# Ordering of register-valued semaphore waits in the attention, routing and combine phases of a hand-synchronised AdaLN block with attention and top-2 experts

A Trainium2 kernel in raw Bass, reviewed for correctness before it was run.

## The reference

~~~python
import numpy as np
import jax
import jax.numpy as jnp
def _softmax(x, axis=-1):
    return jax.nn.softmax(x, axis=axis)
def _gelu(x):
    return jax.nn.gelu(x, approximate=True)
def _silu(x):
    return jax.nn.silu(x)
def _sigmoid(x):
    return jax.nn.sigmoid(x)
def _layernorm(x, axis=-1, eps=1e-05):
    m = jnp.mean(x, axis=axis, keepdims=True)
    v = jnp.var(x, axis=axis, keepdims=True)
    return (x - m) / jnp.sqrt(v + eps)
def _scatter_add(tgt, idx, src, axis=0):
    return tgt.at[idx].add(src)
def _segment_sum(src, seg, n):
    return jax.ops.segment_sum(src, seg, n)
kernel_name = 'mk_adaln_d1_jaxref_r4_23281b'
def setup_inputs(seed: int=0):
    np.random.seed(seed)
    _w = jnp.asarray
    def _L0_attn_setup():
        import jax, jax.numpy as jnp
        import numpy as np
        B, T, C = (64, 64, 256)
        N_HEAD, HEAD_SIZE, KV_RANK = (16, 64, 128)
        BLOCK_SIZE = 64
        key = jax.random.key(seed)
        ks = jax.random.split(key, 5)
        HD = N_HEAD * HEAD_SIZE
        def init(k, shape):
            fan_in = shape[0]
            bound = 1.0 / np.sqrt(fan_in)
            return jax.random.uniform(k, shape, jnp.float32, -bound, bound)
        return {'x': jax.random.normal(ks[0], (B, T, C), jnp.float32), 'w_kv_down': init(ks[1], (C, KV_RANK)), 'w_kv_up': init(ks[2], (KV_RANK, 2 * HD)), 'w_q': init(ks[3], (C, HD)), 'w_out': init(ks[4], (HD, C))}
    _L0_attn_in = _L0_attn_setup()
    def _L0_ffn_setup():
        import jax, jax.numpy as jnp
        import numpy as np
        E, K, D, F = (8, 2, 256, 1024)
        EPS = 1e-06
        B, S = (2, 256)
        key = jax.random.key(seed)
        ks = jax.random.split(key, 6)
        s_in = 1.0 / np.sqrt(D)
        s_mid = 1.0 / np.sqrt(F)
        return {'x': jax.random.normal(ks[0], (B, S, D), dtype=jnp.float32), 'Wg': jax.random.normal(ks[1], (D, E), dtype=jnp.float32) * s_in, 'gamma': jnp.ones((E, D), dtype=jnp.float32), 'beta': jnp.zeros((E, D), dtype=jnp.float32), 'W1': jax.random.normal(ks[2], (E, D, F), dtype=jnp.float32) * s_in, 'b1': jnp.zeros((E, F), dtype=jnp.float32), 'W2': jax.random.normal(ks[3], (E, F, D), dtype=jnp.float32) * s_mid, 'b2': jnp.zeros((E, D), dtype=jnp.float32)}
    _L0_ffn_in = _L0_ffn_setup()
    _L0_c = _w((lambda *s: np.random.randn(*s).astype(np.float32) * 0.05)(4, 256))
    _L0_wmod = _w((lambda *s: np.random.randn(*s).astype(np.float32) * 0.05)(256, 6 * 256) * 256 ** (-0.5))
    _d = {'L0_attn_x': _L0_attn_in['x'], 'L0_attn_w_kv_down': _L0_attn_in['w_kv_down'], 'L0_attn_w_kv_up': _L0_attn_in['w_kv_up'], 'L0_attn_w_q': _L0_attn_in['w_q'], 'L0_attn_w_out': _L0_attn_in['w_out'], 'L0_ffn_Wg': _L0_ffn_in['Wg'], 'L0_ffn_gamma': _L0_ffn_in['gamma'], 'L0_ffn_beta': _L0_ffn_in['beta'], 'L0_ffn_W1': _L0_ffn_in['W1'], 'L0_ffn_b1': _L0_ffn_in['b1'], 'L0_ffn_W2': _L0_ffn_in['W2'], 'L0_ffn_b2': _L0_ffn_in['b2'], 'L0_c': _L0_c, 'L0_wmod': _L0_wmod}
    _x0 = _d['L0_attn_x']
    _d['L0_attn_x'] = jax.random.normal(jax.random.fold_in(jax.random.key(seed), 1), (4, 1024, 256), dtype=_x0.dtype)
    del _x0
    return _d
def reference(L0_attn_x, L0_attn_w_kv_down, L0_attn_w_kv_up, L0_attn_w_q, L0_attn_w_out, L0_ffn_Wg, L0_ffn_gamma, L0_ffn_beta, L0_ffn_W1, L0_ffn_b1, L0_ffn_W2, L0_ffn_b2, L0_c, L0_wmod):
    def _L0_attn_ref(x, w_kv_down, w_kv_up, w_q, w_out):
        import jax, jax.numpy as jnp
        import numpy as np
        B, T, C = (64, 64, 256)
        N_HEAD, HEAD_SIZE, KV_RANK = (16, 64, 128)
        BLOCK_SIZE = 64
        Bx, Tx, Cx = x.shape
        HD = N_HEAD * HEAD_SIZE
        latent_kv = x @ w_kv_down
        kv = latent_kv @ w_kv_up
        k, v = (kv[..., :HD], kv[..., HD:])
        k = k.reshape(Bx, Tx, N_HEAD, HEAD_SIZE)
        v = v.reshape(Bx, Tx, N_HEAD, HEAD_SIZE)
        q = (x @ w_q).reshape(Bx, Tx, N_HEAD, HEAD_SIZE)
        scale = HEAD_SIZE ** (-0.5)
        att = jnp.einsum('bqhd,bkhd->bhqk', q, k) * scale
        causal = jnp.tril(jnp.ones((Tx, Tx), dtype=bool))
        att = jnp.where(causal, att, -jnp.inf)
        att = jax.nn.softmax(att, axis=-1)
        y = jnp.einsum('bhqk,bkhd->bqhd', att, v)
        y = y.reshape(Bx, Tx, HD)
        return y @ w_out
    def _L0_ffn_ref(x, Wg, gamma, beta, W1, b1, W2, b2):
        import jax, jax.numpy as jnp
        import numpy as np
        E, K, D, F = (8, 2, 256, 1024)
        EPS = 1e-06
        B, S = (2, 256)
        orig_shape = x.shape
        xf = x.reshape(-1, orig_shape[-1])
        scores = xf @ Wg
        w, idx = jax.lax.top_k(scores, K)
        w = jax.nn.softmax(w, axis=-1)
        mu = jnp.mean(xf, axis=-1, keepdims=True)
        var = jnp.var(xf, axis=-1, keepdims=True)
        xhat = (xf - mu) * jax.lax.rsqrt(var + EPS)
        normed = xhat[None, :, :] * gamma[:, None, :] + beta[:, None, :]
        h = jax.nn.relu(jnp.einsum('end,edf->enf', normed, W1) + b1[:, None, :])
        out = jnp.einsum('enf,efd->end', h, W2) + b2[:, None, :] + xf[None, :, :]
        cw = jnp.sum(w[..., None] * jax.nn.one_hot(idx, E, dtype=w.dtype), axis=1)
        y = jnp.einsum('ne,end->nd', cw, out)
        return y.reshape(orig_shape)
    x = L0_attn_x
    mod = (_silu(L0_c) @ L0_wmod).reshape(L0_c.shape[0], 6, 1, -1)
    sa, ca, ga, sb, cb, gb = (mod[:, 0], mod[:, 1], mod[:, 2], mod[:, 3], mod[:, 4], mod[:, 5])
    ga = (2 * (ga >= 0) - 1) * jnp.maximum(jnp.abs(ga), 0.25)
    gb = (2 * (gb >= 0) - 1) * jnp.maximum(jnp.abs(gb), 0.25)
    h = _layernorm(x, axis=-1) * (1 + ca) + sa
    x = x + ga * _L0_attn_ref(h, L0_attn_w_kv_down, L0_attn_w_kv_up, L0_attn_w_q, L0_attn_w_out)
    h = _layernorm(x, axis=-1) * (1 + cb) + sb
    x = x + gb * _L0_ffn_ref(h, L0_ffn_Wg, L0_ffn_gamma, L0_ffn_beta, L0_ffn_W1, L0_ffn_b1, L0_ffn_W2, L0_ffn_b2)
    return x
_drawn_inputs = setup_inputs
def setup_inputs(seed=0):
    import zlib
    import numpy as np
    out = dict(_drawn_inputs(seed))
    spreads = {'L0_ffn_gamma': (1.0, 0.6),
     'L0_ffn_beta': (0.0, 2.0),
     'L0_ffn_b1': (0.0, 2.0),
     'L0_ffn_b2': (0.0, 2.0)}
    factors = {'L0_attn_w_kv_down': 8.0,
     'L0_attn_w_kv_up': 8.0,
     'L0_attn_w_q': 8.0,
     'L0_attn_w_out': 8.0,
     'L0_ffn_Wg': 6.883,
     'L0_ffn_W1': 8.0,
     'L0_ffn_W2': 6.395}
    for name, (base, spread) in spreads.items():
        noise = np.random.default_rng([zlib.crc32(name.encode()), seed]).standard_normal(out[name].shape)
        drawn = base * np.exp(spread * noise) if base else spread * noise
        out[name] = jnp.asarray(drawn.astype(out[name].dtype))
    for name, factor in factors.items():
        out[name] = (out[name] * factor).astype(out[name].dtype)
    return out
~~~

## The kernel before

This version failed with a data race:

~~~text
RaceCondition: Single-core race (core 0)
WRITE(f_spot_p) without proper synchronization with prior op WRITE(f_spot_p) which is Pool instruction #214, but this WRITE is only synchronized with Pool instructions through #197.
Prior Instruction I-7193 :  PL Memset wait:S[f_res_done]>=R[Pool_tmp_7190] out=[dt.float32@f_spot_p_set:[[1, 128], [1, 1]]] mode=Const constant=0 
Current Instruction I-7222 :  PL Memset wait:S[f_res_done]>=R[Pool_tmp_7185] out=[dt.float32@f_spot_p_set:[[1, 128], [1, 1]]] mode=Const constant=0 
~~~

Parts that the change does not touch are left out, as marked.

~~~python
from contextlib import ExitStack
import concourse.bass as bass
from concourse import mybir
ALU = mybir.AluOpType
ACT = mybir.ActivationFunctionType
AX_X = mybir.AxisListType.X
F32 = mybir.dt.float32
F32R = mybir.dt.float32r
BF16 = mybir.dt.bfloat16
I32 = mybir.dt.int32
U32 = mybir.dt.uint32
ds = bass.ds
P = 128
B, T, C = 4, 1024, 256
H, D = 16, 64
HD = H * D
R = 128
E, TOP, F = 8, 2, 1024
N = B * T
TILES = N // P
G = 4
GROUPS = TILES // G
GB = T // (G * P)
KC = C // P
FC = F // P
QT = T // P
PAIRS = H // 2
NP = B * PAIRS
SCALE = float(D) ** -0.5
EPS_LN = 1e-5
EPS_FFN = 1e-6
MASKED = -1e30
REGION = N + P
ET = (N * TOP) // P + E
ETP = ET
CH = 2 * E * KC + E * FC + B * KC
DMA = 16
def need(eng, sem, value):
    if isinstance(value, int) and value <= 0:
        return
    eng.wait_ge(sem, value)
def held(eng, sem, value, spot):
    need(eng, sem, value)
    if not isinstance(value, int):
# ... lines 45 to 71 left out
def block_kernel(nc, x, wkd, wku, wq, wo, wg, gamma, beta, w1, b1, w2, b2, c, wmod, out):
    top = ExitStack()
    with top:
        def sb(name, shape, dt=F32, ctx=top):
            return ctx.enter_context(nc.sbuf_tensor(name, shape, dt))
        def ps(name, cols, ctx):
            return ctx.enter_context(nc.psum_tensor(name, [P, cols], F32))
        def sem(name):
            return top.enter_context(nc.semaphore(name))
        xf = x.rearrange("b t c -> (b t) c")
        outf = out.rearrange("b t c -> (b t) c")
        def dram(name, shape):
            return nc.dram_tensor(name, shape, F32, kind="Internal").ap()
# ... lines 85 to 136 left out
def setup(nc, sb, ps, sem, v):
    with ExitStack() as mem:
# ... lines 139 to 164 left out
        with nc.Block() as block:
# ... lines 166 to 181 left out
            def _(pool):
# ... lines 183 to 186 left out
                pool.memset(v["zeros"][:, :], 0.0).then_inc(s_const, 1)
                pool.memset(v["mhalf"][:, :], -0.5).then_inc(s_const, 1)
                pool.memset(v["tri8"][:, :, :], 1.0).then_inc(s_const, 1)
                pool.memset(v["counts"][:, :], 0.0).then_inc(s_const, 1)
# ... lines 191 to 229 left out
            def _(dve):
# ... lines 231 to 233 left out
                dve.wait_ge(s_exp, 1)
                dve.wait_ge(s_link, link.inc(dve.tensor_scalar(dT[:, :], eT[:, :], 1.0, None, ALU.add)))
                dve.wait_ge(s_link, link.inc(dve.reciprocal(qT[:, :], dT[:, :])))
                dve.tensor_tensor(silu[:, :, :].rearrange("p b k -> p (b k)"), cT, qT[:, :], ALU.mult).then_inc(s_silu, 1)
# ... lines 238 to 243 left out
                link.k += 1
                dve.tensor_scalar(cols[:, KC * B:], p_cols[:, KC * B:2 * KC * B], 1.0, None, ALU.add).then_inc(s_link, 1)
                link.k += 1
                dve.wait_ge(s_rows, 1)
                dve.wait_ge(s_link, link.inc(dve.tensor_copy(rows[:, :], p_rows[0:B, :])))
                for n, w in enumerate((2, 5)):
# ... lines 250 to 254 left out
                    dve.wait_ge(s_link, link.inc(dve.scalar_tensor_tensor(
                        out=g, in0=sgn[:, n, :], scalar=-1.0, in1=mag2[:, n, :], op0=ALU.add, op1=ALU.mult)))
                g = rows[:, 4 * C:5 * C]
                dve.tensor_scalar(g, g, 1.0, None, ALU.add).then_inc(s_rowsdone, 1)
def before(nc, sb, ps, sem, xf, wkd, wku, v_d, hT, latT, ident, mhalf, mod_cols):
    with ExitStack() as mem:
        xt = sb("b_x", [P, G, C], ctx=mem)
# ... lines 262 to 265 left out
        rstd = sb("b_rstd", [P, G], ctx=mem)
        spot = sb("b_spot", [P, 1], ctx=mem)
        w_kd = sb("b_wkd", [P, KC, R], ctx=mem)
        w_v = sb("b_wv", [R, HD], ctx=mem)
# ... lines 270 to 289 left out
        with nc.Block() as block:
# ... lines 291 to 311 left out
            def _(pool):
                def body(g):
                    pool.wait_ge(var_ready, g + 1)
                    pool.tensor_tensor(rstd[:, :], ve[:, :], mhalf[:, :], ALU.pow).then_inc(rstd_ready, 1)
                rounds(pool, body, GROUPS)
            @block.vector
            def _(dve):
                def body(g):
                    done = Tally(stats, g, 2 * G)
                    dve.wait_ge(x_in, DMA * (g + 1))
                    for j in range(G):
                        at = done.inc(dve.bn_stats(st[:, j, :], xt[:, j, :]))
                    held(dve, stats, at, spot[:, :])
                    for j in range(G):
                        at = done.inc(dve.bn_aggr(mv[:, j, :], st[:, j, :]))
                    dve.wait_ge(stats, at)
                    dve.tensor_scalar(ve[:, :], mv[:, :, 1], EPS_LN, None, ALU.add).then_inc(var_ready, 1)
                    dve.wait_ge(rstd_ready, g + 1)
                    need(dve, xT_done, g)
# ... lines 331 to 375 left out
                        act.activation(hT[:, k, ds(g * (G * P), G * P)], p_x[:, k * 512:(k + 1) * 512], ACT.Identity,
                                       scale=mod_cols[:, 1, k, ds(b, 1)], bias=mod_cols[:, 0, k, ds(b, 1)]).then_inc(h_done, 1)
                    act.wait_ge(lat_copied, g + 1)
                    act.copy(latT[:, ds(g * (G * P), G * P)], lat[:, :]).then_inc(latT_done, 1)
                    for j in range(G):
                        k = j % 2
                        act.wait_ge(v_done, G * g + j + 1)
                        need(act, v_out[k], DMA * (2 * g + j // 2))
                        act.copy(vt[:, k, 512:HD], p_v[k][:, 512:HD]).then_inc(v_hi, 1)
                rounds(act, body, GROUPS)
UNITS = 2 * QT
BLOCKS = [u // 2 + 1 for u in range(UNITS)]
ROUNDS = [(n + 3) // 4 for n in BLOCKS]
FIRST_ROUND = [sum(ROUNDS[:u]) for u in range(UNITS + 1)]
NR = FIRST_ROUND[UNITS]
PROJECT_AT = (3, 6, 9, 12)
def attend(nc, sb, ps, sem, wq, wku, v_d, y_d, hT, latT, ident, causal):
    with ExitStack() as mem:
        q_s = [sb(f"a_q{k}", [P, 2, T], F32R, ctx=mem) for k in range(2)]
        k_a = [sb(f"a_ka{k}", [P, 2, T], F32R, ctx=mem) for k in range(2)]
        k_b = [sb(f"a_kb{k}", [P, 2, T], F32R, ctx=mem) for k in range(2)]
        high = sb("a_high", [P, 2, T], F32R, ctx=mem)
        low = sb("a_low", [P, 2, T], F32R, ctx=mem)
        w_q = sb("a_wq", [P, 2, KC, P], ctx=mem)
        w_k = sb("a_wk", [R, 2, P], ctx=mem)
        vals = sb("a_v", [P, 2, QT, P], ctx=mem)
        prob = sb("a_p", [P, 4, T], ctx=mem)
        scor = sb("a_s", [P, 2, T], ctx=mem)
        probT = sb("a_pT", [P, 2, 2, QT, P], ctx=mem)
        yT = sb("a_yT", [P, 2, T], ctx=mem)
        nmax = sb("a_nmax", [P, 2, UNITS], ctx=mem)
        rsum = sb("a_rsum", [P, 2, UNITS], ctx=mem)
        rinv = sb("a_rinv", [P, 2, UNITS], ctx=mem)
        p_s = [ps(f"a_ps{k}", T, mem) for k in range(2)]
        p_t = [ps(f"a_pt{k}", 512, mem) for k in range(2)]
        p_y = ps("a_py", 512, mem)
        p_p = ps("a_pp", 512, mem)
        w_ready = [sem(f"a_w_ready{k}") for k in range(2)]
        v_ready = [sem(f"a_v_ready{k}") for k in range(2)]
        qk_ready = [sem(f"a_qk_ready{k}") for k in range(2)]
        y_out = [sem(f"a_y_out{k}") for k in range(2)]
        projected = sem("a_projected")
        high_done = sem("a_high_done")
        low_done = sem("a_low_done")
        s_done = sem("a_s_done")
        max_done = sem("a_max_done")
        exp_done = sem("a_exp_done")
        inv_done = sem("a_inv_done")
        norm_done = sem("a_norm_done")
        t_done = sem("a_t_done")
        pT_ready = sem("a_pT_ready")
        pv_done = sem("a_pv_done")
        y_copied = sem("a_y_copied")
        QK = 12 * DMA
        def both(eng, body):
            body(0, 0)
            body(1, 1)
            with eng.Fori(1, NP // 2 - 1) as m:
                body(2 * m, 0)
                body(2 * m + 1, 1)
            body(NP - 2, 0)
            body(NP - 1, 1)
        def half(n, k):
            return n // 2 if isinstance(n, int) else (n - k) // 2
        def column(n):
            return (n // PAIRS) * T
        with nc.Block() as block:
# ... lines 443 to 493 left out
            def _(pe):
# ... lines 495 to 506 left out
                def score(n, k, u):
                    i, h = u // 2, u % 2
                    if u == 0:
                        pe.wait_ge(qk_ready[k], QK * (half(n, k) + 1))
                    need(pe, max_done, UNITS * n + u - 1)
                    for at, w in chunks(i):
                        for part, keys in enumerate((k_a[k], k_b[k])):
                            mm = pe.matmul(p_s[h][:, at:at + w], q_s[k][:, h, i * P:(i + 1) * P],
                                           keys[:, h, at:at + w], start=(part == 0), stop=(part == 1))
                    mm.then_inc(s_done, 1)
                def turn(n, u):
                    pe.wait_ge(norm_done, UNITS * n + u + 1)
                    for r in range(ROUNDS[u]):
                        at = FIRST_ROUND[u] + r
# ... lines 521 to 536 left out
                def body(n, k):
                    first = isinstance(n, int) and n == 0
                    last = isinstance(n, int) and n == NP - 1
                    for u in range(UNITS):
                        score(n, k, u)
                        if u >= 2:
                            turn(n, u - 2)
                        elif not first:
                            turn(n - 1, UNITS + u - 2)
                        if u % 2 == 0:
                            if u >= 4:
# ... lines 548 to 554 left out
                both(pe, body)
                turn(NP - 1, UNITS - 2)
                values(NP - 1, 1, QT - 2)
                turn(NP - 1, UNITS - 1)
                values(NP - 1, 1, QT - 1)
            @block.scalar
            def _(act):
# ... lines 562 to 566 left out
                def exponent(n, k, u):
                    w = BLOCKS[u] * P
                    act.wait_ge(max_done, UNITS * n + u + 1)
                    need(act, t_done, NR * n + FIRST_ROUND[u - 3] if u >= 4 else NR * (n - 1) + FIRST_ROUND[UNITS + u - 3])
                    act.activation(prob[:, u % 4, 0:w], scor[:, u % 2, 0:w], ACT.Exp, scale=-1.0,
                                   bias=nmax[:, k, u:u + 1], accum_out=rsum[:, k, u:u + 1]).then_inc(exp_done, 1)
# ... lines 573 to 577 left out
                        if r == 0:
                            need(act, pv_done, QT * n + i - 1)
                        blocks = min(4, BLOCKS[u] - 4 * r)
                        act.copy(probT[:, i % 2, h, 4 * r:4 * r + blocks, :].rearrange("p j c -> p (j c)"),
                                 p_t[at % 2][:, 0:blocks * P]).then_inc(pT_ready, 1)
                def body(n, k):
                    first = isinstance(n, int) and n == 0
                    last = isinstance(n, int) and n == NP - 1
                    for u in range(UNITS):
                        exponent(n, k, u)
                        if u >= 2:
                            take(n, u - 2)
                        elif not first:
                            take(n - 1, UNITS + u - 2)
                        if u in PROJECT_AT and not last:
                            if u == PROJECT_AT[0]:
                                act.wait_ge(qk_ready[k], QK * (half(n, k) + 1))
                            part_high(n + 1, PROJECT_AT.index(u))
                for r in range(4):
                    part_high(0, r)
                both(act, body)
                take(NP - 1, UNITS - 2)
                take(NP - 1, UNITS - 1)
            @block.vector
            def _(dve):
                def part_low(n, r):
                    dve.wait_ge(high_done, 4 * n + r + 1)
                    col = slice((r % 2) * 512, (r % 2 + 1) * 512)
                    dve.tensor_tensor(low[:, r // 2, col], p_p[:, :], high[:, r // 2, col].bitcast(F32),
                                      ALU.subtract).then_inc(low_done, 1)
                def maximum(n, k, u):
                    i, h = u // 2, u % 2
                    w = BLOCKS[u] * P
                    dve.wait_ge(s_done, UNITS * n + u + 1)
                    dve.tensor_tensor_reduce(out=scor[:, h, 0:w], in0=p_s[h][:, 0:w],
                                             in1=causal[:, T - w:T], scale=-SCALE, scalar=3e38,
                                             op0=ALU.add, op1=ALU.min,
                                             accum_out=nmax[:, k, u:u + 1]).then_inc(max_done, 1)
                def normalise(n, k, u):
                    w = BLOCKS[u] * P
                    dve.wait_ge(exp_done, UNITS * n + u + 1)
                    dve.reciprocal(rinv[:, k, u:u + 1], rsum[:, k, u:u + 1]).then_inc(inv_done, 1)
                    dve.wait_ge(inv_done, UNITS * n + u + 1)
                    dve.tensor_scalar(prob[:, u % 4, 0:w], prob[:, u % 4, 0:w], rinv[:, k, u:u + 1], None,
                                      ALU.mult).then_inc(norm_done, 1)
                def result(n, k, i):
                    dve.wait_ge(pv_done, QT * n + i + 1)
                    if i == 0:
                        need(dve, y_out[k], DMA * half(n, k))
                    dve.tensor_copy(yT[:, k, i * P:(i + 1) * P], p_y[:, 0:P]).then_inc(y_copied, 1)
                def body(n, k):
                    first = isinstance(n, int) and n == 0
                    last = isinstance(n, int) and n == NP - 1
                    for u in range(UNITS):
                        maximum(n, k, u)
                        if u >= 1:
                            normalise(n, k, u - 1)
                        elif not first:
                            normalise(n - 1, 1 - k, UNITS - 1)
                        if u % 2 == 0:
                            if u >= 4:
                                result(n, k, u // 2 - 2)
                            elif not first:
                                result(n - 1, 1 - k, QT + u // 2 - 2)
                        if u in PROJECT_AT and not last:
                            if u == PROJECT_AT[0]:
                                dve.wait_ge(qk_ready[k], QK * (half(n, k) + 1))
# ... lines 645 to 647 left out
                both(dve, body)
                normalise(NP - 1, 1, UNITS - 1)
                result(NP - 1, 1, QT - 2)
                result(NP - 1, 1, QT - 1)
def after(nc, sb, ps, sem, xf, y_d, wo, wg, w1, w2, w_all, w_in, x1_d, h2_d, rows_d, ident, mhalf,
          before_me, ones_bf, iota_e, base_e, mod_bc, counts, best, chosen, place):
    with ExitStack() as mem:
        spot = sb("c_spot", [P, 1], ctx=mem)
        spot_p = sb("c_spot_p", [P, 1], ctx=mem)
        w_o = sb("c_wo", [P, PAIRS, C], ctx=mem)
        w_g = sb("c_wg", [P, KC, E], ctx=mem)
# ... lines 659 to 694 left out
        h2_out = sem("c_h2_out")
        xh_done = sem("c_xh_done")
        hT_done = sem("c_hT_done")
        hT_copied = sem("c_hT_copied")
# ... lines 699 to 703 left out
        LINKS = 42
        with nc.Block() as block:
            @block.sync
            def _(sp):
                sp.dma_start(w_o[:, :, :], wo.rearrange("(a p) n -> p a n", p=P)).then_inc(c_w, DMA)
                sp.dma_start(w_g[:, :, :], wg.rearrange("(k p) n -> p k n", p=P)).then_inc(c_w, DMA)
                def load(g):
                    b, half = g // GB, g % GB
                    need(sp, o_done, g)
                    sp.dma_start(y_t[:, :, :], y_d[ds(b * PAIRS, PAIRS), :, ds(half * (G * P), G * P)]
                                 .rearrange("a p t -> p a t")).then_inc(y_in, DMA)
                    need(sp, x1_done, g)
                    sp.dma_start(xt[:, :, :], xf[ds(g * (G * P), G * P), :].rearrange("(j p) c -> p j c", p=P)).then_inc(x_in, DMA)
                def store(g):
                    sp.wait_ge(x1_done, g + 1)
                    sp.dma_start(x1_d[ds(g * (G * P), G * P), :].rearrange("(j p) c -> p j c", p=P), x1[:, :, :]).then_inc(x1_out, DMA)
                    sp.wait_ge(h2_done, g + 1)
                    sp.dma_start(h2_d[ds(g * (G * P), G * P), :].rearrange("(j p) c -> p j c", p=P), h2[:, :, :]).then_inc(h2_out, DMA)
                load(0)
                for e in range(E):
                    sp.dma_start(w_all[:, e, 0:KC * F].rearrange("p (k f) -> p k f", k=KC),
                                 w1[e].rearrange("(k p) f -> p k f", p=P)).then_inc(w_in, DMA)
                    sp.dma_start(w_all[:, e, KC * F:].rearrange("p (k c) -> p k c", k=FC),
                                 w2[e].rearrange("(k p) c -> p k c", p=P)).then_inc(w_in, DMA)
                with sp.Fori(0, GROUPS - 1) as g:
                    load(g + 1)
                    store(g)
                store(GROUPS - 1)
                sp.wait_ge(x1_out, DMA * GROUPS)
                sp.wait_ge(h2_out, DMA * GROUPS)
            @block.gpsimd
            def _(pool):
                def body(g):
                    for n in range(2):
                        pool.wait_ge(var_ready, 2 * g + n + 1)
                        pool.tensor_tensor(rstd[:, n, :], ve[:, n, :], mhalf[:, :], ALU.pow).then_inc(rstd_ready, 1)
                    pool.wait_ge(pos_done, g + 1)
                    held(pool, xh_done, g + 1, spot_p[:, :])
                    for j in range(G):
                        for t in range(TOP):
                            a = j * TOP + t
                            pool.indirect_dma_start(rows_d[:, :], bass.IndirectOffsetOnAxis(ap=posu[:, a:a + 1], axis=0),
                                                    xh[:, j, :], None).then_inc(sent, DMA)
                rounds(pool, body, GROUPS)
                pool.wait_ge(sent, DMA * TOP * TILES)
            @block.tensor
            def _(pe):
                pe.wait_ge(c_w, 2 * DMA)
                def body(g):
                    pe.wait_ge(y_in, DMA * (g + 1))
                    need(pe, x1_done, g)
                    for j in range(G):
                        for a in range(PAIRS):
                            mm = pe.matmul(p_o[:, j * C:(j + 1) * C], y_t[:, a, j * P:(j + 1) * P], w_o[:, a, :],
                                           start=(a == 0), stop=(a == PAIRS - 1))
                    mm.then_inc(o_done, 1)
                    pe.wait_ge(h2_done, g + 1)
                    need(pe, hT_copied, g * KC)
                    for j in range(G):
                        for k in range(KC):
                            mm = pe.transpose(p_x[:, k * 512 + j * P:k * 512 + (j + 1) * P],
                                              h2[:, j, k * P:(k + 1) * P], ident[:, :])
                    mm.then_inc(hT_done, 1)
                    pe.wait_ge(hT_copied, g * KC + KC)
                    for j in range(G):
                        for k in range(KC):
                            mm = pe.matmul(p_r[:, j * E:(j + 1) * E], h2T[:, k, j * P:(j + 1) * P], w_g[:, k, :],
                                           start=(k == 0), stop=(k == KC - 1))
                    mm.then_inc(r_done, 1)
                    pe.wait_ge(mark_done, g + 1)
                    for j in range(G):
# ... lines 775 to 789 left out
            def _(dve):
                def body(g):
# ... lines 792 to 795 left out
                    def all_tiles(make, before_plain=True):
# ... lines 797 to 800 left out
                        else:
                            held(dve, chain, at, spot[:, :])
                    def rows_of(w):
                        return over(mod_bc[:, ds(b, 1), w, :].rearrange("p a c -> p (a c)"), 1, G)
                    def two(w):
                        return over(mod_bc[:, ds(b, 1), w, :].rearrange("p a c -> p (a c)"), 1, 2)
                    def norm_stats(n, src, eps):
                        all_tiles(lambda j: dve.bn_stats(st[:, n, j, :], src[:, j, :]), False)
                        all_tiles(lambda j: dve.bn_aggr(mv[:, n, j, :], st[:, n, j, :]))
                        dve.tensor_scalar(ve[:, n, :], mv[:, n, :, 1], eps, None, ALU.add).then_inc(var_ready, 1)
                        dve.wait_ge(rstd_ready, 2 * g + n + 1)
                    dve.wait_ge(o_done, g + 1)
                    dve.wait_ge(x_in, DMA * (g + 1))
                    need(dve, x1_out, DMA * g)
                    for i in range(2):
                        link(dve.tensor_tensor(xn[:, 2 * i:2 * i + 2, :], p_o[:, i * 512:(i + 1) * 512].rearrange("p (j c) -> p j c", c=C),
                                               two(0), ALU.mult))
                    dve.tensor_tensor(x1[:, :, :], xn[:, :, :], xt[:, :, :], ALU.add).then_inc(x1_done, 1)
                    dve.wait_ge(x1_done, g + 1)
                    norm_stats(0, x1, EPS_LN)
# ... lines 821 to 823 left out
                    link(dve.tensor_tensor(xn[:, :, :], xn[:, :, :], rows_of(2), ALU.mult))
                    dve.tensor_tensor(h2[:, :, :], xn[:, :, :], rows_of(1), ALU.add).then_inc(h2_done, 1)
                    dve.wait_ge(h2_done, g + 1)
                    norm_stats(1, h2, EPS_FFN)
                    need(dve, sent, DMA * TOP * G * g)
                    for j in range(G):
                        ins = dve.tensor_scalar(xh[:, j, :], h2[:, j, :], mv[:, 1, j, 0:1], rstd[:, 1, j:j + 1],
                                                ALU.subtract, ALU.mult)
                    ins.then_inc(xh_done, 1)
                    dve.wait_ge(r_done, g + 1)
                    held(dve, chain, links.inc(dve.tensor_copy(sc[:, :, :], p_r[:, 0:G * E].rearrange("p (j e) -> p j e", e=E))),
                         spot[:, :])
                    all_tiles(lambda j: dve.max(m8[:, j, :], sc[:, j, :]), False)
                    all_tiles(lambda j: dve.max_index(i8[:, j, :], m8[:, j, :], sc[:, j, :]))
# ... lines 838 to 841 left out
                    links.inc(dve.tensor_copy(chosen[:, ds(g * G, G), :, :], one[:, :, :, :]))
                    dve.tensor_tensor(mark[:, :, :], one[:, :, 0, :], one[:, :, 1, :], ALU.add).then_inc(mark_done, 1)
                    dve.wait_ge(mark_done, g + 1)
                    link(dve.reduce_sum(msum[:, :], mark[:, :, :].rearrange("p j e -> p e j"), AX_X))
                    dve.wait_ge(rank_done, g + 1)
                    links.inc(dve.tensor_tensor(counts[:, :], counts[:, :], msum[:, :], ALU.add))
                    link(dve.tensor_tensor(rank[:, :, :], p_k[:, 0:G * E].rearrange("p (j e) -> p j e", e=E),
                                           over(base_e, 1, G), ALU.add))
                    link(dve.tensor_tensor(prod[:, :, :, :], one[:, :, :, :], over(rank[:, :, :], 2, TOP), ALU.mult))
                    link(dve.reduce_sum(pos[:, :, :], prod[:, :, :, :], AX_X))
# ... lines 852 to 855 left out
def plan(nc, sb, ps, sem, rows_d, ones_bf, counts, zeros, base_e, part, iota_t, steps, tri8,
         best, chosen, place, gate, plan_e, plan_r, gather_at):
    with ExitStack() as mem:
        cnt = sb("d_cnt", [P, E], ctx=mem)
# ... lines 860 to 887 left out
        with nc.Block() as block:
# ... lines 889 to 903 left out
            def _(dve):
# ... lines 905 to 909 left out
                link(dve.tensor_copy(cnt[:, :], p_n[:, 0:E]))
                link(dve.tensor_tensor(pad[:, :], cnt[:, :], base_e, ALU.add))
                dve.tensor_scalar(padu[:, :], pad[:, :], part, None, ALU.add).then_inc(pad_done, 1)
                link(dve.tensor_tensor(more[:, :, :], over(cnt[:, :], 2, 32), over(steps, 1, E), ALU.is_gt))
                link(dve.reduce_sum(tl[:, :], more[:, :, :], AX_X))
                link(dve.tensor_tensor(sel[:, :, :], tri8[:, :, :], over(tl[:, :], 1, E), ALU.mult))
                link(dve.reduce_sum(end[:, :], sel[:, :, :], AX_X))
                link(dve.tensor_tensor(start[:, :], end[:, :], tl[:, :], ALU.subtract))
                link(dve.tensor_scalar(lim[:, 0:1], end[:, E - 1:E], -1.0, None, ALU.add))
                link(dve.tensor_tensor(lim[:, 1:2], lim[:, 0:1], start[:, E - 1:E], ALU.max))
                link(dve.tensor_scalar(jc[:, :], iota_t, lim[:, 1:2], None, ALU.min))
# ... lines 921 to 926 left out
                link(dve.scalar_tensor_tensor(out=rl[:, :], in0=ex[:, :], scalar=float(REGION), in1=rw[:, :],
                                              op0=ALU.mult, op1=ALU.add))
                link(dve.tensor_copy(plan_e[:, :], ex[:, :]))
                link(dve.tensor_copy(plan_r[:, :], rl[:, :]))
# ... lines 931 to 934 left out
                link(dve.reduce_sum(by[:, :], moved[:, :, :], AX_X))
                link(dve.tensor_tensor(gather_at[:, :], by[:, :], place[:, :, :].rearrange("p n t -> p (n t)"), ALU.add))
                dve.wait_ge(eg_done, 1)
                link(dve.tensor_scalar(dn[:, :], eg[:, :], 1.0, None, ALU.add))
                link(dve.reciprocal(gate[:, :, 0], dn[:, :]))
                link(dve.tensor_tensor(gate[:, :, 1], eg[:, :], gate[:, :, 0], ALU.mult))
                link(dve.tensor_tensor(gate[:, :, 2], gate[:, :, 0], gate[:, :, 1], ALU.add))
def experts(nc, sb, ps, sem, w_all, w_in, rows_d, eo_d, b2, ident, bias1, norm_g, norm_b,
            plan_e, plan_r):
    with ExitStack() as mem:
# ... lines 945 to 974 left out
        with nc.Block() as block:
# ... lines 976 to 1062 left out
            def _(dve):
                dve.wait_ge(b2_in, DMA)
                def start_x(j, k):
# ... lines 1066 to 1068 left out
                    for c in range(KC):
                        dve.tensor_scalar(xT[:, c, :], p_x[:, c * P:(c + 1) * P], norm_g[:, ds(e, 1), c],
                                          norm_b[:, ds(e, 1), c], ALU.mult, ALU.add).then_inc(xT_ready, 1)
                def finish(j, k):
                    e = dve.value_load(plan_e[0:1, ds(j, 1)], min_val=0, max_val=E - 1)
                    dve.wait_ge(o_done, j + 1)
                    need(dve, y_out[k], DMA * half(j, k))
                    dve.tensor_tensor(yo[:, k, :], p_o[:, 0:C], b2_bc[:, ds(e, 1), :].rearrange("p a c -> p (a c)"),
                                      ALU.add).then_inc(y_done, 1)
                def hidden(j):
                    e = dve.value_load(plan_e[0:1, ds(j, 1)], min_val=0, max_val=E - 1)
                    dve.wait_ge(hT_done, 2 * j + 2)
                    need(dve, o_done, j)
                    for f in range(4):
                        dve.tensor_scalar(hT[:, 4 + f, :], p_t[1][:, f * P:(f + 1) * P], bias1[:, ds(e, 1), 4 + f], 0.0,
                                          ALU.add, ALU.max).then_inc(hT_hi, 1)
                start_x(0, 0)
                start_x(1, 1)
                hidden(0)
                def body(j, k):
                    if not (isinstance(j, int) and j == ET - 1):
                        start_x(j + 1, 1 - k)
                    finish(j - 1, 1 - k)
                    hidden(j)
                body(1, 1)
                with dve.Fori(1, ET // 2 - 1) as m:
                    body(2 * m, 0)
                    body(2 * m + 1, 1)
                body(ET - 2, 0)
                body(ET - 1, 1)
                finish(ET - 1, 1)
def combine(nc, sb, sem, eo_d, x1_d, h2_d, outf, mod_bc, gate, gather_at):
    with ExitStack() as mem:
        spot_p = sb("f_spot_p", [P, 1], ctx=mem)
        at_now = sb("f_at", [P, 2, G * TOP], U32, ctx=mem)
        rows = sb("f_rows", [P, 2, G, TOP, C], ctx=mem)
        x1 = sb("f_x1", [P, 2, G, C], ctx=mem)
        h2 = sb("f_h2", [P, 2, G, C], ctx=mem)
        acc = sb("f_acc", [P, G, C], ctx=mem)
        res = sb("f_res", [P, 2, G, C], ctx=mem)
        at_ready = sem("f_at_ready")
        rows_in = [sem(f"f_rows_in{k}") for k in range(2)]
        x_in = [sem(f"f_x_in{k}") for k in range(2)]
        chain = sem("f_chain")
        res_done = sem("f_res_done")
        stored = [sem(f"f_stored{k}") for k in range(2)]
        LINKS = 3 * G + 1
        def groups(eng, body):
            body(0, 0)
            body(1, 1)
            with eng.Fori(1, GROUPS // 2) as m:
                body(2 * m, 0)
                body(2 * m + 1, 1)
        def half(g, k):
            return g // 2 if isinstance(g, int) else (g - k) // 2
        with nc.Block() as block:
            @block.gpsimd
            def _(pool):
                def body(g, k):
                    pool.wait_ge(at_ready, g + 1)
                    held(pool, res_done, g - 1, spot_p[:, :])
                    for j in range(G):
                        for t in range(TOP):
                            a = j * TOP + t
                            pool.indirect_dma_start(rows[:, k, j, t, :], None, eo_d[:, :],
                                                    bass.IndirectOffsetOnAxis(ap=at_now[:, k, a:a + 1], axis=0)).then_inc(rows_in[k], DMA)
                groups(pool, body)
            @block.sync
            def _(sp):
                def tokens(g):
                    return ds(g * (G * P), G * P)
                def body(g, k):
                    need(sp, res_done, g - 1)
                    sp.dma_start(x1[:, k, :, :], x1_d[tokens(g), :].rearrange("(j p) c -> p j c", p=P)).then_inc(x_in[k], DMA)
                    sp.dma_start(h2[:, k, :, :], h2_d[tokens(g), :].rearrange("(j p) c -> p j c", p=P)).then_inc(x_in[k], DMA)
                groups(sp, body)
            @block.scalar
            def _(act):
                def body(g, k):
                    act.wait_ge(res_done, g + 1)
                    act.dma_start(outf[ds(g * (G * P), G * P), :].rearrange("(j p) c -> p j c", p=P), res[:, k, :, :]).then_inc(stored[k], DMA)
                groups(act, body)
                for k in range(2):
                    act.wait_ge(stored[k], DMA * GROUPS // 2)
            @block.vector
            def _(dve):
                def where(g, k):
                    need(dve, rows_in[k], DMA * G * TOP * half(g, k))
                    dve.tensor_copy(at_now[:, k, :], gather_at[:, ds(g * (G * TOP), G * TOP)]).then_inc(at_ready, 1)
                def body(g, k):
                    b = g // GB
                    if not (isinstance(g, int) and g >= GROUPS - 1):
                        where(g + 1, 1 - k)
                    dve.wait_ge(rows_in[k], DMA * G * TOP * (half(g, k) + 1))
                    dve.wait_ge(x_in[k], 2 * DMA * (half(g, k) + 1))
                    need(dve, stored[k], DMA * half(g, k))
                    need(dve, res_done, g)
                    links = Tally(chain, g, LINKS)
                    for j in range(G):
                        at = links.inc(dve.tensor_scalar(acc[:, j, :], rows[:, k, j, 0, :], gate[:, ds(g * G + j, 1), 0], None, ALU.mult))
                    dve.wait_ge(chain, at)
                    for j in range(G):
                        at = links.inc(dve.scalar_tensor_tensor(out=acc[:, j, :], in0=rows[:, k, j, 1, :],
                                                                scalar=gate[:, ds(g * G + j, 1), 1], in1=acc[:, j, :],
                                                                op0=ALU.mult, op1=ALU.add))
                    dve.wait_ge(chain, at)
                    for j in range(G):
                        at = links.inc(dve.scalar_tensor_tensor(out=acc[:, j, :], in0=h2[:, k, j, :],
                                                                scalar=gate[:, ds(g * G + j, 1), 2], in1=acc[:, j, :],
                                                                op0=ALU.mult, op1=ALU.add))
                    dve.wait_ge(chain, at)
                    gb = over(mod_bc[:, ds(b, 1), 3, :].rearrange("p a c -> p (a c)"), 1, G)
                    dve.wait_ge(chain, links.inc(dve.tensor_tensor(acc[:, :, :], acc[:, :, :], gb, ALU.mult)))
                    dve.tensor_tensor(res[:, k, :, :], acc[:, :, :], x1[:, k, :, :], ALU.add).then_inc(res_done, 1)
                where(0, 0)
                body(0, 0)
# ... lines 1185 to 1190 left out
_INS = ['L0_attn_x', 'L0_attn_w_kv_down', 'L0_attn_w_kv_up', 'L0_attn_w_q', 'L0_attn_w_out', 'L0_ffn_Wg',
        'L0_ffn_gamma', 'L0_ffn_beta', 'L0_ffn_W1', 'L0_ffn_b1', 'L0_ffn_W2', 'L0_ffn_b2', 'L0_c', 'L0_wmod']
_OUTS = [((B, T, C), 'float32')]
def kernel(**inputs):
# ... lines 1195 to 1200 left out
    for name in _INS:
        a = _np.ascontiguousarray(inputs[name])
        arrays[f"in_{name}_dram"] = a
        args.append(nc.dram_tensor(f"in_{name}_dram", a.shape, _mybir.dt.from_np(a.dtype), kind="ExternalInput").ap())
    for i, (shape, dtype) in enumerate(_OUTS):
        dt = _mybir.dt.from_np(_np.dtype(dtype))
        args.append(nc.dram_tensor(f"out_{i}_dram", shape, dt, kind="ExternalOutput").ap())
# ... lines 1208 to 1212 left out
~~~

## The change

The change removes the unordered writes to the small tile whose only purpose is to give a register-valued wait an instruction to sit on. In the combine phase the Pool engine now carries that wait on a small `tensor_tensor` which counts itself on a new semaphore `carried`, so each trip's write to `f_spot_p` follows the previous one. The routing phase gets the same kind of carrier on Pool. In attention, the vector engine's wait on `s_done` moves to a memset through `held`, so that `tensor_tensor_reduce` no longer has to hold a register-valued wait.

~~~diff
--- before.py
+++ after.py
@@ -405,8 +405,9 @@
         yT = sb("a_yT", [P, 2, T], ctx=mem)
         nmax = sb("a_nmax", [P, 2, UNITS], ctx=mem)
         rsum = sb("a_rsum", [P, 2, UNITS], ctx=mem)
         rinv = sb("a_rinv", [P, 2, UNITS], ctx=mem)
+        spot = sb("a_spot", [P, 1], ctx=mem)
         p_s = [ps(f"a_ps{k}", T, mem) for k in range(2)]
         p_t = [ps(f"a_pt{k}", 512, mem) for k in range(2)]
         p_y = ps("a_py", 512, mem)
         p_p = ps("a_pp", 512, mem)
@@ -607,9 +608,9 @@
                                       ALU.subtract).then_inc(low_done, 1)
                 def maximum(n, k, u):
                     i, h = u // 2, u % 2
                     w = BLOCKS[u] * P
-                    dve.wait_ge(s_done, UNITS * n + u + 1)
+                    held(dve, s_done, UNITS * n + u + 1, spot[:, :])
                     dve.tensor_tensor_reduce(out=scor[:, h, 0:w], in0=p_s[h][:, 0:w],
                                              in1=causal[:, T - w:T], scale=-SCALE, scalar=3e38,
                                              op0=ALU.add, op1=ALU.min,
                                              accum_out=nmax[:, k, u:u + 1]).then_inc(max_done, 1)
@@ -737,9 +738,10 @@
                     for n in range(2):
                         pool.wait_ge(var_ready, 2 * g + n + 1)
                         pool.tensor_tensor(rstd[:, n, :], ve[:, n, :], mhalf[:, :], ALU.pow).then_inc(rstd_ready, 1)
                     pool.wait_ge(pos_done, g + 1)
-                    held(pool, xh_done, g + 1, spot_p[:, :])
+                    pool.wait_ge(xh_done, g + 1)
+                    pool.tensor_tensor(spot_p[:, :], mhalf[:, 0:1], mhalf[:, 0:1], ALU.add)
                     for j in range(G):
                         for t in range(TOP):
                             a = j * TOP + t
                             pool.indirect_dma_start(rows_d[:, :], bass.IndirectOffsetOnAxis(ap=posu[:, a:a + 1], axis=0),
@@ -1105,8 +1107,9 @@
         x1 = sb("f_x1", [P, 2, G, C], ctx=mem)
         h2 = sb("f_h2", [P, 2, G, C], ctx=mem)
         acc = sb("f_acc", [P, G, C], ctx=mem)
         res = sb("f_res", [P, 2, G, C], ctx=mem)
+        carried = sem("f_carried")
         at_ready = sem("f_at_ready")
         rows_in = [sem(f"f_rows_in{k}") for k in range(2)]
         x_in = [sem(f"f_x_in{k}") for k in range(2)]
         chain = sem("f_chain")
@@ -1125,9 +1128,11 @@
             @block.gpsimd
             def _(pool):
                 def body(g, k):
                     pool.wait_ge(at_ready, g + 1)
-                    held(pool, res_done, g - 1, spot_p[:, :])
+                    need(pool, res_done, g - 1)
+                    need(pool, carried, g)
+                    pool.tensor_tensor(spot_p[:, :], gate[:, 0, 0:1], gate[:, 0, 0:1], ALU.add).then_inc(carried, 1)
                     for j in range(G):
                         for t in range(TOP):
                             a = j * TOP + t
                             pool.indirect_dma_start(rows[:, k, j, t, :], None, eo_d[:, :],
~~~

## The check

The check is the build for the chip, then a run in the instruction-level simulator with its race detector on. The run must end, and the outputs must be finite and agree with the reference within bounds. The ways it can end:

A. it passes
B. a data race: two accesses to the same memory (SBUF, PSUM or DRAM) that nothing orders, a PSUM bank conflict among them
C. a semaphore race: a wait that different increments can meet, or an increment or clear that is not ordered with a wait and can change what the wait sees
D. deadlock or hang: instructions wait on each other for ever, whether the build finds the cycle, the simulator stops, or the run times out
E. NaN or inf turns up in an output or on the way
F. wrong values: finite, but they differ from the reference by more than the check allows
G. a read of memory that was never written or still holds another tile's data, or an access out of bounds
H. the build refuses the kernel: no space, an operand or instruction that the hardware rules do not allow, or a check of the builder such as low-precision accumulation
I. the chip stops the program with an error

## The review, before the run

**The reported race, `f_spot_p`.** Pool is the only writer and nobody reads the tile, so only write-after-write matters. The old Pool stream in combine had one memset and eight indirect DMAs per loop trip, and nothing made Pool wait on its own engine work. The detector saw order only through #197.

The new code has `need(pool, carried, g)` before a `tensor_tensor` that ends in `.then_inc(carried, 1)`. Trip 0 skips the wait because `need` returns on 0, trip 1 waits for 1, and the loop trips wait for 2 to 7. Before trip g exactly g increments have been issued, all by earlier Pool instructions. The wait is always satisfiable, only one set of increments can meet it, and it orders every pair.

**Other waits in that body.** `at_ready >= g+1` and `res_done >= g-1` still precede the DMAs on the same in-order Pool queue. `rows[:, k]` is refilled only after body g-2 has finished reading it. `at_now[:, k]` is rewritten only after `rows_in[k]` reaches 128 per earlier trip, which is 8 DMAs of 16.

**Carrier operands.** `gate[:, 0, 0:1]` is [P, 1], because `gate` is indexed elsewhere as `gate[:, :, 0]` and `gate[:, ds(g * G + j, 1), 0]`. The plan phase writes all of `gate[:, :, 0]`, a block boundary separates the phases, and combine only reads it. `mhalf[:, 0:1]` comes from a tile that setup fills and that Pool already reads for `ALU.pow`. Pool already runs fp32 `tensor_tensor` in this kernel.

**`c_spot_p` in the routing phase.** It has no semaphore of its own. In trip g+1 Pool first runs the two `rstd` instructions, which increment `rstd_ready`. DVE waits for these in `norm_stats` and only later increments `xh_done`, on which Pool waits before writing the spot again. The second `rstd` instruction follows the previous spot write in Pool order, so the write is covered transitively. The old memset had the same cover and ran without complaint.

**New `a_spot` memset on DVE.** This place deserves the least trust, because the write has no counter.
- `held` emits the memset only for register values, so the statically numbered bodies (n = 0, 1, NP-2, NP-1) have none.
- Inside the loop every `maximum(n, k, u)` is followed by a `normalise`; at u = 0 it is `normalise(n - 1, 1 - k, UNITS - 1)`.
- Each `normalise` runs `reciprocal(...).then_inc(inv_done, 1)` and then `dve.wait_ge(inv_done, UNITS * n + u + 1)`.
- That reciprocal comes after the memset, so DVE is ordered past it before the next memset, across the back edge as well.
- The reduce still follows `s_done`, because the memset ahead of it in the same queue holds that wait. `before` and `after` already use this form ahead of `bn_aggr` and `max`.

**Space.** One [P, 1] fp32 column is added to roughly 123 KiB of attention tiles plus the persistent ones. PSUM still uses 8 banks in attention (4 + 2 + 1 + 1). One more semaphore is added.

**Rest of combine, which the earlier run had only begun.**
- The chain count is `LINKS = 3 * G + 1` = 13, against 4 + 4 + 4 + 1 increments.
- `acc` reuse is covered by `need(dve, res_done, g)`.
- `res[:, k]` reuse is covered by `stored[k]`, whose final wait of 64 equals four stores of 16.
- `x_in[k]` counts two loads per trip, and `res_done >= g-1` guards their reuse.

**Numerics.** The carriers feed no result. In combine, `gate[..., 2]` is the sum of the two gates and restores the residual once; `gb` and `x1` follow as in the reference. The earlier run stopped before any comparison, so final values remain untested, and some code in the other phases is not shown. A further refusal of some register-valued wait at build is possible but unlikely, since the previous version reached the simulator.

Chances: A 0.75, B 0.07, C 0.01, D 0.03, E 0.01, F 0.07, G 0.01, H 0.04, I 0.01.

Forecast: A

## The result

The version passed the check.

## Why

**Combine, `f_spot_p`.** The earlier run decides what was missing. It reported that the Pool write "is only synchronized with Pool instructions through #197" while the prior write was #214. The old body waited on `at_ready` and on `res_done` for `g - 1`. Reaching trip g+1 that way requires `res_done >= g`, which shows only that the vector engine finished group g-1. It says nothing of Pool's own memset in trip g.

The new lines close this directly: `need(pool, carried, g)`, then the carrier with `.then_inc(carried, 1)`. GROUPS is 8. Trip 0 skips the wait, trip 1 waits for 1, and the loop (m = 1 to 3) waits for 2 through 7. Exactly g increments precede trip g.

Leaving out the wait would leave consecutive writes unordered, as before. Waiting for `g + 1` would make the carrier wait for its own increment, which is a hang. Both slips are not run.

**Combine, buffer reuse.** `need(pool, res_done, g - 1)` is kept, so the refill of `rows[:, k]` follows body g-2, the last reader of that half. The carrier reads `gate[:, 0, 0:1]`, written in the earlier plan block and only read here. Its result is not used.

**Attention, `a_spot`.** This write has no counter of its own. In the register-valued trips each `maximum` is followed by a `normalise`. There, `dve.reciprocal(...)` ends in `.then_inc(inv_done, 1)`, and `dve.wait_ge(inv_done, UNITS * n + u + 1)` follows. The reciprocal comes after the memset in the same stream, so the wait covers the memset before the next one. The call `normalise(n - 1, 1 - k, UNITS - 1)` at u = 0 keeps this true across trips. Two `maximum` calls with no such wait between them would have left two vector-engine writes that nothing shown orders; that form is not run.

**Attention, the reduce.** `tensor_tensor_reduce` still comes after the `s_done` wait, in the register-valued trips through the memset ahead of it on the same engine. Its PSUM read therefore still follows the matmuls, and the passing race detector agrees.

**Routing, `c_spot_p`.** The new carrier has no increment. Pool's `rstd` instructions in the next trip come after it and increment `rstd_ready`. The vector engine waits on that in `norm_stats` before it increments `xh_done`, and Pool waits on `xh_done` before writing the tile again. The earlier version wrote this tile at the same point when `g` was a register value, and its run went on into combine before reporting a race. So this site was not the reported fault.

**What is not settled.** Three sites changed together, and no run isolates one. The `carried` chain is the only edit that touches the reported tile. Nothing shown proves that the attention or routing edits were needed. The last line of the body of `held` is left out. That it issues a memset is read from the tool message, which shows `PL Memset` carrying the register-valued wait. The pass also shows that the values agree with the reference within the check's bounds, which the earlier run never reached.

## On a chip

The simulator pass does not show that a wait carried by a Pool `tensor_tensor` also holds back the indirect DMAs issued after it on a chip. The Trainium skill's "Advanced Engine Details and Errata" says that engine instructions are queued with their waits while the sequencer goes on reading, and which way these DMA starts fall is not shown. The successive spot writes themselves look safe on Pool, since by "GPSIMD Engine Reference" each core serves the same partitions of every instruction in order.

## The review in hindsight

The forecast was right. The deciding step was to count `carried` over all eight trips: the skipped wait in trip 0, then 1 through 7, each of which the increments of earlier Pool instructions meet. That closes both the reported race and the self-wait hang.

The second useful step was to treat the uncounted `a_spot` write as the weakest place and then look for a later same-engine increment with a wait. It found `inv_done` in `normalise`, and checked u = 0 and the back edge as well. The routing tile was argued in the same way through `rstd_ready` and `xh_done`.

The space figure of about 123 KiB agrees with the listed attention tiles. No real flaw affects the forecast. It could have added that the old `res_done` wait was too weak: in trip g it shows only that group g-2 is finished, and it says nothing of Pool's own memset in trip g-1.

## What to carry to other kernels

When a dummy instruction is added to carry a wait, its output tile is a real write, and repeated writes to it by Pool or the vector engine need an order that the race detector can see. Give the carrier its own increment and wait for exactly the number of earlier trips, or find a later same-engine compute instruction whose increment the writing engine waits on, directly or through a chain, before the next write. If the order is instead to rest on another engine's semaphore that is already being waited on, check that it is raised only after a wait that covers the previous trip's carrier; one that reports only the trip before that does not cover it.
